# A change to a kernel

A Trainium2 kernel in raw Bass. Each change is traced through the code before it is run; then its result is given, and at the end why.

## The inputs

From the reference program:

~~~python
kernel_name = 'mk_perceiver_d1_seqx_r4_10d737'
~~~

The reference program's inputs, by name, type and shape:

~~~text
x: float32 [32, 64, 256]
ctx_1024: float32 [32, 256, 256]
mask_B_ik0: int32 [32]
L0_xattn_Wq: float32 [256, 256]
L0_xattn_Wk: float32 [256, 256]
L0_xattn_Wv: float32 [256, 256]
L0_xattn_Wo: float32 [256, 256]
L0_attn_wq: float32 [16, 64, 256]
L0_attn_wk: float32 [16, 64, 256]
L0_attn_wv: float32 [16, 64, 256]
L0_attn_wo: float32 [256, 1024]
L0_ffn_W_in: float32 [256, 1024]
L0_ffn_b_in: float32 [1024]
L0_ffn_W_out: float32 [1024, 256]
L0_ffn_b_out: float32 [256]
~~~

## The kernel

This version passes the check below. Parts that the changes do not touch are left out, as marked.

~~~python
from contextlib import ExitStack
import concourse.bass as bass
from concourse import mybir
ALU = mybir.AluOpType
ACT = mybir.ActivationFunctionType
AX = mybir.AxisListType
F32 = mybir.dt.float32
# ... lines 8 to 13 stand in the diff
H = 16
XE = D // H
E = 64
HE = H * E
FF = 1024
TOK = B * SQ
TILES = TOK // P
QUADS = TILES // 2
KC = D // P
HP = H // 2
HI, LO = 0, 1
# ... lines 25 to 27 left out
ROUND = 1.5 * 2.0 ** 23
def after(eng, sem, n):
    if isinstance(n, int) and n <= 0:
        return
    eng.wait_ge(sem, n)
def apart(eng, waited):
    eng.sem_inc(waited, 1)
def f32(ap):
    return ap.bitcast(F32)
# ... lines 37 to 42 left out
        last = pe.matmul(out, wl, xh, start=False, stop=(k == n - 1))
    return last
def build(nc, x, ctxT, xwq, xwk, xwv, xwo, awq, awk, awv, awo, w_inT, b_in, w_out, b_out, out):
    with ExitStack() as whole:
        def keep(name, shape, dt):
            return whole.enter_context(nc.sbuf_tensor(name, shape, dt))
        X = keep("X", [P, TILES, D], F32)
# ... lines 50 to 52 left out
        half = keep("half", [P, 2], F32)
        raw = keep("raw", [P, 4, KC * HE], F32)
        XN3 = raw[:, 2:4, :].rearrange("p a (t d) -> p (a t) d", d=D)
        ffn = Ffn(
            WI=keep("WIq", [P, FF // P, D], BF16),
            WO=keep("WO_ints", [P, FF // P, D], F32R),
            w_max=keep("w_max", [P, 2, FF // P], F32),
            w_scale=keep("w_scale", [P, 2, FF // P], F32),
            w_step=keep("w_step", [P, 2, FF // P], F32),
            x_tile_max=keep("x_tile_max", [P, QUADS], F32),
            XN=XN3)
        raw_in = [whole.enter_context(nc.semaphore(f"raw_in{m}")) for m in range(4)]
        cross_attention(nc, X, ident, identb, causal, half, x, ctxT, xwq, xwk, xwv, xwo,
                        raw, raw_in, (awq, awk, awv, awo))
        self_attention(nc, X, ident, identb, causal, half, raw, raw_in, ffn, w_inT, w_out)
        feed_forward(nc, X, ident, identb, half, ffn, b_in, b_out, out)
class Ffn:
    def __init__(self, **tensors):
        self.WI, self.WO = tensors["WI"], tensors["WO"]
        self.w_max, self.w_scale, self.w_step = tensors["w_max"], tensors["w_scale"], tensors["w_step"]
        self.XN, self.x_tile_max = tensors["XN"], tensors["x_tile_max"]
def statistics_of(dve, stats, mv, X, quad, stats_done, mv_done, waited):
    for t in range(2):
        dve.bn_stats(stats[:, t, :], X[:, bass.ds(2 * quad + t, 1), :].rearrange("p a d -> p (a d)")
                     ).then_inc(stats_done, 1)
    for t in range(2):
        dve.wait_ge(stats_done, 2 * quad + t + 1)
        apart(dve, waited)
        dve.bn_aggr(mv[:, t, :], stats[:, t, :]).then_inc(mv_done, 1)
def rstd_of_quad(pool, vare, rstd, mv, half, quad, mv_done, vare_done, rstd_done, waited):
    pool.wait_ge(mv_done, 2 * quad + 2)
    apart(pool, waited)
    pool.tensor_scalar(vare[:, :], mv[:, :, 1], LN_EPS, None, ALU.add).then_inc(vare_done, 1)
    pool.wait_ge(vare_done, quad + 1)
    pool.tensor_tensor(rstd[:, :], vare[:, :], half[:, :], ALU.pow).then_inc(rstd_done, 1)
def constants(pool, consts, ident, identb, causal, half):
# ... lines 89 to 98 left out
    in_turn(pool.memset(half[:, :], -0.5))
    in_turn(pool.memset(causal[:, :, :], 0.0))
    for s in range(2):
        rows = slice(64 * s, 64 * s + 64)
        in_turn(pool.affine_select(out=causal[rows], in_=causal[rows], compare_op=ALU.is_ge, fill=MASKED,
                                   base=0, pattern=[[0, HP], [-1, SQ]], channel_multiplier=1))
    assert made == CONSTS
def cross_attention(nc, X, ident, identb, causal, half, x, ctxT, xwq, xwk, xwv, xwo,
# ... lines 107 to 111 left out
    PAIRS = TILES
# ... lines 113 to 116 left out
    with ExitStack() as ctx:
        def sb(name, shape, dt):
            return ctx.enter_context(nc.sbuf_tensor(name, shape, dt))
        def ps(name, shape):
            return ctx.enter_context(nc.psum_tensor(name, shape, F32))
        def sem(name):
            return ctx.enter_context(nc.semaphore("x_" + name))
        wraw = sb("wraw", [P, 4, KC, D], F32)
        W = [sb(f"W{s}", [P, 4, KC, D], F32R) for s in "hl"]
# ... lines 126 to 159 left out
        waited = sem("waited")
# ... lines 161 to 168 left out
        oth, otl, y_done, x_done = sem("oth"), sem("otl"), sem("y"), sem("x")
# ... lines 170 to 181 left out
        def steps(eng, body):
            body(0, False)
            with eng.Fori(1, QUADS - 1) as i:
                body(i, False)
            body(QUADS - 1, True)
        def q_restacked(eng, quads):
            eng.wait_ge(qraw_pool, RESTACK // 2)
            eng.wait_ge(qraw_in, RESTACK * quads - RESTACK // 2)
        def restack_q(eng, done, r, quads_taken, groups=range(4)):
            after(eng, lo, r + 1)
            apart(eng, waited)
            after(eng, q_taken, 2 * quads_taken)
            for jj in groups:
                for u, part in enumerate((HI, LO, HI)):
                    eng.dma_start(Qraw[32 * u:32 * u + 32, jj],
                                  f32(QS[part][32 * jj:32 * jj + 32])).then_inc(done, 16)
        block = ctx.enter_context(nc.Block())
        @block.sync
        def _(sp):
# ... lines 201 to 213 left out
            def restack_k(b, r, chunks_done):
                after(sp, lo, r + 1)
                apart(sp, waited)
# ... lines 217 to 227 left out
            def body(i, last):
                p = 2 * i
                if not last:
                    restack_q(sp, qraw_in, EV0 + EV * i + 3, i + 1)
                    restack_k(0, EV0 + EV * i + 5, CHUNKS * (p + 1))
                    restack_k(1, EV0 + EV * i + 9, CHUNKS * (p + 2))
            steps(sp, body)
        @block.gpsimd
        def _(pool):
            constants(pool, consts, ident, identb, causal, half)
            def rstd_of(n):
                pool.wait_ge(ln_mv, 2 * n + 2)
                apart(pool, waited)
                pool.tensor_scalar(vare[:, :], mv[:, :, 1], LN_EPS, None, ALU.add).then_inc(ln_ve, 1)
                pool.wait_ge(ln_ve, n + 1)
                pool.tensor_tensor(rstd[:, :], vare[:, :], half[:, :], ALU.pow).then_inc(ln_rs, 1)
            def ctx_low(b, n):
                pool.wait_ge(ctx_hi, n)
                pool.tensor_tensor(CS[LO][:, :, :], CT[b][:, :, :], f32(CS[HI][:, :, :]), ALU.subtract).then_inc(ctx_lo, 1)
# ... lines 247 to 258 left out
            for u in range(4):
                rows = rows_of[32 * u:32 * u + 32, :]
                pool.memset(rows, 1.0).then_inc(rows_made, 1)
# ... lines 262 to 272 left out
            def body(i, last):
                if not (isinstance(i, int) and i == 0):
                    take_q(1, i, CHUNKS * 2 * i)
                if not last:
                    rstd_of(i + 1)
                if not last:
                    ctx_low(0, 2 * i + 3)
                    take_q(0, i + 1, CHUNKS * (2 * i + 1))
                    ctx_low(1, 2 * i + 4)
            steps(pool, body)
        @block.tensor
        def _(pe):
# ... lines 285 to 288 left out
            def project(r, k_, kind, part, pair, q_needs=None):
                after(pe, lo, r - 1)
                bank = pJ[k_ % 2]
# ... lines 292 to 344 left out
            def project_out(pair):
                pe.wait_ge(otl, pair + 1)
                after(pe, x_done, pair)
                split_matmul(pe, pY[:, :], parts(OT), weights(3)).then_inc(y_done, 1)
            pe.wait_ge(consts, CONSTS)
            for r, (kind, ahead, part) in enumerate(AHEAD):
                if kind != "X":
                    pe.wait_ge(w_lo, W_ORDER.index("QKV".index(kind)) + 1)
# ... lines 353 to 357 left out
            def body(i, last):
                first = isinstance(i, int) and i == 0
                for s in range(16):
                    if not (last and s >= 14):
                        score(i, s + 2)
                    turn(i, s)
                    if event(i, s, last):
                        r, k, kind, ahead, part = event(i, s, last)
                        project(r, k, kind, part, 2 * i + ahead, r - 1)
                    if not (first and s == 0):
                        weigh(i, s - 1, last)
                    if s == 11 or (s == 3 and not first):
                        project_out(2 * i + (s - 11) // 8)
# ... lines 371 to 380 left out
        def reused(eng, i, kind, ahead):
            if i is None:
                if kind == "K" and ahead == 1:
                    eng.wait_ge(kst_in[0], RESTACK)
                return
            if kind == "K":
                eng.wait_ge(kst_in[(ahead - 1) % 2], RESTACK * (i + (ahead + 1) // 2))
# ... lines 388 to 392 left out
        def _(act):
# ... lines 394 to 398 left out
            def high(r, k, kind, ahead, part, i):
                act.wait_ge(proj, r + 1)
                reused(act, i, kind, ahead)
                bank = pJ[k % 2]
                if kind == "V":
                    act.activation(V[ahead % 2][:, 2 * part, :], bank[:, 0:D], ACT.Copy).then_inc(hi, 1)
                else:
                    dst, how, kw = target(HI, kind, part)
                    act.activation(dst, bank[:, :].rearrange(how, **kw) if kw else bank[:, :], ACT.Copy).then_inc(hi, 1)
            def ctx_high(b, loads, proj_done):
                act.wait_ge(ctx_in[b], 16 * loads)
                after(act, proj, proj_done)
                act.activation(CS[HI][:, :, :], CT[b][:, :, :], ACT.Copy).then_inc(ctx_hi, 1)
# ... lines 412 to 418 left out
            def copy_turned(i, s):
                act.wait_ge(turned, 16 * i + s + 1)
                after(act, pv_done, 16 * i + s - 1)
                act.activation(PT[s % 2][:, :, :, :], pT[s % 2][:, :, :, :], ACT.Copy).then_inc(pt_done, 1)
            def take_even(pair):
                act.wait_ge(pv_done, CHUNKS * (pair + 1))
                act.activation(Oeven[:, :, :, :], pO[:, :, :, 0, :], ACT.Copy, scale=rows_of[:, 0:1]).then_inc(o_even, 1)
# ... lines 426 to 432 left out
            def split_w(m):
                act.wait_ge(w_in[m], 16)
                act.activation(W[HI][:, m], wraw[:, m], ACT.Copy).then_inc(w_hi, 1)
# ... lines 436 to 445 left out
            def body(i, last):
                first = isinstance(i, int) and i == 0
                for s in range(16):
                    if s == 0 and not last:
                        load_ctx(2 * i + 2, 0, 2 * i + 1)
                    if s == 2 and not last:
                        load_ctx(2 * i + 3, 1, 2 * i + 2)
                    if not (last and s == 15):
                        exps(i, s + 1)
                    if s == 9 or (s == 1 and not first):
                        take_even(2 * i + (s - 9) // 8)
                    copy_turned(i, s)
                    if event(i, s - 1, last):
                        r, k, kind, ahead, part = event(i, s - 1, last)
                        high(r, k, kind, ahead, part, i)
                    if s == 10 or (s == 2 and not first):
                        o_high(2 * i + (s - 10) // 8)
                    if s == 3 and not last:
                        ctx_high(0, i + 2, EV0 + EV * i + 3)
                    if s == 10 and not last:
                        ctx_high(1, i + 2, EV0 + EV * i + 8)
# ... lines 467 to 470 left out
        def _(dve):
            def low(r, k, kind, ahead, part, i):
                dve.wait_ge(hi, r + 1)
                reused(dve, i, kind, ahead)
                bank = pJ[k % 2]
                if kind == "V":
                    dve.tensor_copy(V[ahead % 2][:, 2 * part + 1, :], bank[:, D:2 * D]).then_inc(lo, 1)
                else:
                    dst, how, kw = target(LO, kind, part)
                    high = f32(target(HI, kind, part)[0])
                    dve.tensor_tensor(dst, bank[:, :].rearrange(how, **kw) if kw else bank[:, :], high,
                                      ALU.subtract).then_inc(lo, 1)
            def statistics(i, quad):
                for t in range(2):
                    dve.bn_stats(stats[:, t, :], X[:, bass.ds(2 * quad + t, 1), :].rearrange("p a d -> p (a d)")
                                 ).then_inc(ln_st, 1)
                for t in range(2):
                    dve.wait_ge(ln_st, 2 * quad + t + 1)
                    apart(dve, waited)
                    dve.bn_aggr(mv[:, t, :], stats[:, t, :]).then_inc(ln_mv, 1)
            def normalize(quad):
                dve.wait_ge(ln_rs, quad + 1)
                for t in range(2):
                    dve.tensor_scalar(XN[:, t, :], X[:, bass.ds(2 * quad + t, 1), :].rearrange("p a d -> p (a d)"),
                                      mv[:, t, 0:1], rstd[:, t:t + 1], ALU.subtract, ALU.mult).then_inc(ln_xn, 1)
# ... lines 496 to 498 left out
            def scale(i, s):
# ... lines 500 to 503 left out
                for t in range(2):
                    dve.tensor_scalar(Pr[s % 2][:, t, :], Pr[s % 2][:, t, :], rinv[s % 2][:, t:t + 1], None, ALU.mult
                                      ).then_inc(scaled, 1)
            def merge(pair):
                dve.wait_ge(o_even, pair + 1)
                after(dve, otl, pair)
                dve.scalar_tensor_tensor(Osum[:, :, :, :], pO[:, :, :, 1, :], rows_of[:, 1:2], Oeven[:, :, :, :],
                                         ALU.mult, ALU.add).then_inc(merged, 1)
            def o_low(pair):
                dve.wait_ge(oth, pair + 1)
                dve.tensor_tensor(OT[LO][:, :, :], Osum[:, :, :, :].rearrange("p g a q -> p g (a q)"),
                                  f32(OT[HI][:, :, :]), ALU.subtract).then_inc(otl, 1)
            def add_rows(pair):
                dve.wait_ge(y_done, pair + 1)
                rows = X[:, bass.ds(pair, 1), :].rearrange("p a d -> p (a d)")
                dve.tensor_tensor(rows, pY[:, :], rows, ALU.add).then_inc(x_done, 1)
            def split_w(n):
                m = W_ORDER[n]
                dve.wait_ge(w_hi, n + 1)
                dve.tensor_tensor(W[LO][:, m], wraw[:, m], f32(W[HI][:, m]), ALU.subtract).then_inc(w_lo, 1)
# ... lines 524 to 527 left out
            dve.tensor_tensor(CS[LO][:, :, :], CT[0][:, :, :], f32(CS[HI][:, :, :]), ALU.subtract).then_inc(ctx_lo, 1)
# ... lines 529 to 531 left out
            for r, (kind, ahead, part) in enumerate(AHEAD):
                if r == 6:
                    row_max(0, 0)
                    row_max(0, 1)
                    scale(0, 0)
                low(r, r, kind, ahead, part, None)
            dve.wait_ge(x_in, 48)
            def body(i, last):
                first = isinstance(i, int) and i == 0
                for s in range(16):
                    if s == 0 and not last:
                        statistics(i, i + 1)
                    if not (last and s >= 14):
                        row_max(i, s + 2)
                    if s == 9 or (s == 1 and not first):
                        merge(2 * i + (s - 9) // 8)
                    if not (last and s == 15):
                        scale(i, s + 1)
                    if event(i, s - 1, last):
                        r, k, kind, ahead, part = event(i, s - 1, last)
                        low(r, k, kind, ahead, part, i)
                    if s == 0 and not last:
                        normalize(i + 1)
                    if s == 10 or (s == 2 and not first):
                        o_low(2 * i + (s - 10) // 8)
                    if s == 12 or (s == 4 and not first):
                        add_rows(2 * i + (s - 12) // 8)
            steps(dve, body)
            merge(PAIRS - 1)
            o_low(PAIRS - 1)
            add_rows(PAIRS - 1)
def self_attention(nc, X, ident, identb, causal, half, raw, raw_in, ffn, w_inT, w_out):
# ... lines 564 to 570 left out
    FK = FF // P
    with ExitStack() as ctx:
        def sb(name, shape, dt):
            return ctx.enter_context(nc.sbuf_tensor("a_" + name, shape, dt))
        def ps(name, shape):
            return ctx.enter_context(nc.psum_tensor("a_" + name, shape, F32))
        def sem(name):
            return ctx.enter_context(nc.semaphore("a_" + name))
        W = [[sb(f"W{m}{s}", [P, KC, HE], F32R) for s in "hl"] for m in range(3)]
        WO = [sb(f"WO{s}", [P, HP, D], F32R) for s in "hl"]
        stats = sb("stats", [P, 2, 6], F32)
        mv = sb("mv", [P, 2, 2], F32)
        vare = sb("vare", [P, 2], F32)
        rstd = sb("rstd", [P, 2], F32)
        stats3 = sb("stats3", [P, 2, 6], F32)
        mv3 = sb("mv3", [P, 2, 2], F32)
        vare3 = sb("vare3", [P, 2], F32)
# ... lines 588 to 593 stand in the diff
        KT = sb("KT", [P, HP, 2 * P], F32)
        V = sb("V", [P, 2, HE], F32)
        rmax = sb("rmax", [P, 8], F32)
        Pr = [sb(f"Pr{s}", [P, 4, 2, SQ], F32) for s in range(4)]
        rsum = [sb(f"rsum{s}", [P, 8], F32) for s in range(4)]
        rinv = [sb(f"rinv{s}", [P, 8], F32) for s in range(4)]
        PT = [sb(f"PT{s}", [P, 4, P], F32) for s in range(2)]
        OT = [[sb(f"OT{t}{s}", [P, HP, P], F32R) for s in "hl"] for t in range(2)]
# ... lines 602 to 608 left out
        waited = sem("waited")
# ... lines 610 to 616 left out
        def o_half(s, b):
            bank = pS[s][:, :].rearrange("p (j n) -> p j n", j=4) if b else pO[s % 2][:, :, :]
            return bank[:, :, SQ * b:SQ * b + SQ]
# ... lines 620 to 623 left out
        def plan(last):
            k, work = 0, []
            for kind, s in PLAN:
                if kind in ("score", "turn", "weigh"):
                    work.append((kind, s, None))
                elif not (last and kind in ("X", "Q", "K")):
# ... lines 630 to 634 left out
        def steps(eng, body):
            body(0, False)
            with eng.Fori(1, QUADS - 1) as i:
                body(i, False)
            body(QUADS - 1, True)
        block = ctx.enter_context(nc.Block())
        @block.sync
        def _(sp):
            for n, w in enumerate((w_inT, w_out)):
                sp.wait_ge(w_lo, n + 1)
                sp.dma_start(raw[:, n, :].rearrange("p (k d) -> p k d", d=D),
                             w.rearrange("(k p) d -> p k d", p=P)).then_inc(ffn_in[n], 16)
        @block.gpsimd
        def _(pool):
            def rstd_of(n):
                rstd_of_quad(pool, vare, rstd, mv, half, n, ln_mv, ln_ve, ln_rs, waited)
            def divide(i, s):
                pool.wait_ge(inverted, 4 * i + s + 1)
                rows = Pr[s][:, :, :, :].rearrange("p j b k -> p (j b) k")
                pool.tensor_tensor(rows, rows, rinv[s][:, :].unsqueeze(2).to_broadcast([P, 8, SQ]), ALU.mult
                                   ).then_inc(weighted, 1)
            rstd_of(0)
            def body(i, last):
                if not last:
                    rstd_of(i + 1)
                if not (isinstance(i, int) and i == 0):
                    rstd_of_quad(pool, vare3, rstd3, mv3, half, i - 1, l3_mv, l3_ve, l3_rs, waited)
# ... lines 662 to 667 stand in the diff
                return [(m[HI][:, k, cols], m[LO][:, k, cols]) for k in range(m[HI].shape[1])]
            def bank_read(kind, part, quad):
                if kind == "X":
                    pe.wait_ge(xt_lo, 2 * quad + part + 1)
                elif kind == "Y":
                    pe.wait_ge(x_done, 2 * quad + part + 1)
                else:
                    pe.wait_ge(by_dve if part % 2 else by_act, COPIES * quad + "QKV".index(kind) * 2 + part // 2 + 1)
            def fill(bank, kind, part, quad):
                out = pJ[bank]
# ... lines 678 to 681 left out
                elif kind in "QK":
                    w = W["QK".index(kind)]
# ... lines 684 to 688 left out
                elif kind == "V":
# ... lines 690 to 692 left out
                else:
                    pe.wait_ge(o_lo, 2 * (4 * quad + 2 * part + 2))
                    last = split_matmul(pe, out[:, 0:D], parts(OT[part]), parts(WO))
                last.then_inc(proj, 1)
            def score(i, s):
# ... lines 698 to 701 left out
                after(pe, o_lo, 2 * (4 * i + s - 3))
                out = pS[s][:, :].rearrange("p (j b k) -> p j b k", j=4, b=2)
                pe.matmul(pS[s][:, :], identb[:, :], causal[:, :, :], start=True, stop=False, skip_group_check=True)
                for jq in range(4):
                    for b in range(2):
                        tok = slice(P * t + SQ * b, P * t + SQ * b + SQ)
                        for h2 in range(2):
                            rows = slice(E * h2, E * h2 + E)
                            last = pe.matmul(out[rows, jq, b, :], QT[rows, 4 * h + jq, tok], KT[rows, 4 * h + jq, tok],
                                             start=False, stop=True, skip_group_check=True)
# ... lines 712 to 718 left out
            def weigh(i, s):
# ... lines 720 to 724 left out
                after(pe, o_lo, 2 * (4 * i + s - 1))
                apart(pe, waited)
# ... lines 727 to 735 left out
            for k, (kind, part) in enumerate(AHEAD):
                if kind != "X":
                    pe.wait_ge(w_lo, "QK".index(kind) + 1)
# ... lines 739 to 742 left out
            def body(i, last):
                held = [("K", 2, i), ("K", 3, i)] if isinstance(i, int) and i == 0 else [("K", 3, i), ("Y", 1, i - 1)]
                for kind, s, k in plan(last):
                    if kind == "score":
                        score(i, s)
                    elif kind == "turn":
                        turn(i, s)
                    elif kind == "weigh":
                        weigh(i, s)
                    else:
                        quad = i if kind in "VY" else i + 1
                        bank_read(*held[k % 2])
                        held[k % 2] = (kind, s, quad)
                        fill(k % 2, kind, s, quad)
            steps(pe, body)
# ... lines 758 to 763 left out
        def reused(eng, i, kind, part):
            if i is None:
                return
            if kind in "QK":
                eng.wait_ge(scored, 4 * i + 4)
            else:
                after(eng, pv_done, 4 * i)
        @block.scalar
        def _(act):
            def split_w(m):
                act.wait_ge(raw_in[m], 16)
                dst = WO[HI][:, :, :].rearrange("p j d -> p (j d)") if m == 3 else W[m][HI][:, :, :].rearrange(
                    "p k n -> p (k n)")
                act.activation(dst, raw[:, m, :], ACT.Copy).then_inc(w_hi, 1)
            def x_high(r, part, bank):
                act.wait_ge(proj, r + 1)
                act.activation(XT[HI][:, part, :], pJ[bank][:, 0:2 * P], ACT.Copy).then_inc(xt_hi, 1)
            def copy(r, kind, part, bank, i):
                act.wait_ge(proj, r + 1)
                reused(act, i, kind, part)
                act.activation(target(kind, part), pJ[bank][:, :], ACT.Copy).then_inc(by_act, 1)
            def exps(i, s):
                act.wait_ge(shifted, 4 * i + s + 1)
                rows = Pr[s][:, :, :, :].rearrange("p j b k -> p (j b k)")
                act.activation(rows, rows, ACT.Exp, scale=E ** -0.5).then_inc(exped, 1)
# ... lines 789 to 793 left out
            def o_high(i, s):
                act.wait_ge(pv_done, 4 * i + s + 1)
                for b in range(2):
                    act.activation(OT[s // 2][HI][:, 4 * (s % 2):4 * (s % 2) + 4, SQ * b:SQ * b + SQ], o_half(s, b),
                                   ACT.Copy).then_inc(o_hi, 1)
# ... lines 799 to 806 left out
            def body(i, last):
                def fills(kind, part):
                    if kind == "V" or not last:
                        k = place(kind, part, last)
                        if kind == "X":
                            x_high(EV0 + EV * i + k, part, k % 2)
                        else:
                            copy(EV0 + EV * i + k, kind, part, k % 2, i)
                exps(i, 0)
                fills("V", 0)
                exps(i, 1)
                exps(i, 2)
                fills("V", 2)
                exps(i, 3)
                fills("X", 0)
                fills("X", 1)
                copy_turned(i, 0)
                fills("Q", 0)
                copy_turned(i, 1)
                o_high(i, 0)
                fills("Q", 2)
                copy_turned(i, 2)
                o_high(i, 1)
                fills("K", 0)
                copy_turned(i, 3)
                o_high(i, 2)
                fills("K", 2)
                o_high(i, 3)
            steps(act, body)
        @block.vector
        def _(dve):
            def split_w(m):
# ... lines 839 to 841 left out
                dve.tensor_tensor(low[:, :, :].rearrange(flat), raw[:, m, :],
                                  f32(high[:, :, :]).rearrange(flat), ALU.subtract).then_inc(w_lo, 1)
            def statistics(quad):
                statistics_of(dve, stats, mv, X, quad, ln_st, ln_mv, waited)
            def last_norm(quad):
                dve.wait_ge(l3_rs, quad + 1)
                for t in range(2):
                    dve.tensor_scalar(ffn.XN[:, bass.ds(2 * quad + t, 1), :].rearrange("p a d -> p (a d)"),
                                      X[:, bass.ds(2 * quad + t, 1), :].rearrange("p a d -> p (a d)"),
                                      mv3[:, t, 0:1], rstd3[:, t:t + 1], ALU.subtract, ALU.mult).then_inc(l3_xn, 1)
# ... lines 852 to 854 left out
            done = 0
            def in_turn(instruction):
# ... lines 857 to 859 left out
                dve.wait_ge(made_w, done)
            def normalize(quad):
                dve.wait_ge(ln_rs, quad + 1)
                for t in range(2):
                    dve.tensor_scalar(XN[:, t, :], X[:, bass.ds(2 * quad + t, 1), :].rearrange("p a d -> p (a d)"),
                                      mv[:, t, 0:1], rstd[:, t:t + 1], ALU.subtract, ALU.mult).then_inc(ln_xn, 1)
# ... lines 866 to 869 left out
            def copy(r, kind, part, bank, i):
                dve.wait_ge(proj, r + 1)
                reused(dve, i, kind, part)
                dve.tensor_copy(target(kind, part), pJ[bank][:, :]).then_inc(by_dve, 1)
            def shift(i, s):
# ... lines 875 to 880 left out
                dve.tensor_tensor(Pr[s][:, :, :, :].rearrange("p j b k -> p (j b) k"), scores,
                                  rmax[:, :].unsqueeze(2).to_broadcast([P, 8, SQ]), ALU.subtract).then_inc(shifted, 1)
# ... lines 883 to 888 left out
            def o_low(i, s):
                hs = slice(4 * (s % 2), 4 * (s % 2) + 4)
                for b in range(2):
                    dve.wait_ge(o_hi, 2 * (4 * i + s) + b + 1)
                    toks = slice(SQ * b, SQ * b + SQ)
                    dve.tensor_tensor(OT[s // 2][LO][:, hs, toks], o_half(s, b), f32(OT[s // 2][HI][:, hs, toks]),
                                      ALU.subtract).then_inc(o_lo, 1)
            def add_rows(r, i, t, bank):
                dve.wait_ge(proj, r + 1)
                rows = X[:, bass.ds(2 * i + t, 1), :].rearrange("p a d -> p (a d)")
                dve.tensor_tensor(rows, pJ[bank][:, 0:D], rows, ALU.add).then_inc(x_done, 1)
            def exact_quotient(q, numerator, a):
# ... lines 901 to 907 left out
                in_turn(dve.tensor_tensor(part, f32(q_hi), f32(a_hi), ALU.mult))
                in_turn(dve.tensor_scalar(left, part, -1.0, numerator, ALU.mult, ALU.add))
                for one, other in ((f32(q_hi), a_lo), (q_lo, f32(a_hi)), (q_lo, a_lo)):
                    in_turn(dve.tensor_tensor(part, one, other, ALU.mult))
                    in_turn(dve.tensor_tensor(left, left, part, ALU.subtract))
                in_turn(dve.tensor_tensor(left, left, r, ALU.mult))
                in_turn(dve.tensor_tensor(q, q, left, ALU.add))
            def rows_max(n):
                dve.wait_ge(ffn_in[n], 16)
                in_turn(dve.tensor_reduce(ffn.w_max[:, n, :], raw[:, n, :].rearrange("p (k d) -> p k d", d=D), AX.X,
                                          ALU.max, apply_absolute_value=True))
            def w_scales():
                flat = "p n f -> p (n f)"
                w_max, w_scale = ffn.w_max[:, :, :], ffn.w_scale[:, :, :]
                in_turn(dve.tensor_scalar(w_max, w_max, 1e-8, None, ALU.max))
                exact_quotient(w_scale.rearrange(flat), 127.0, w_max.rearrange(flat))
                in_turn(dve.reciprocal(ffn.w_step[:, :, :], w_scale))
            def round_w(n):
                for f in range(FK):
                    row = raw[:, n, D * f:D * f + D]
                    dve.tensor_scalar(row, row, ffn.w_scale[:, n, f:f + 1], ROUND, ALU.mult, ALU.add
                                      ).then_inc(w_rounded, 1)
                dve.wait_ge(w_rounded, FK * (n + 1))
                ints = (ffn.WI, ffn.WO)[n]
                dve.tensor_scalar(ints[:, :, :].rearrange("p k d -> p (k d)"), raw[:, n, :], -ROUND, None, ALU.add)
# ... lines 933 to 935 left out
            for r, (kind, part) in enumerate(AHEAD):
# ... lines 937 to 940 left out
                elif part % 2:
                    copy(r, kind, part, r % 2, None)
            def body(i, last):
                def fills(kind, part):
                    if kind in "VY" or not last:
# ... lines 946 to 949 left out
                        elif kind == "Y":
                            add_rows(r, i, part, k % 2)
                        else:
                            copy(r, kind, part, k % 2, i)
                first = isinstance(i, int) and i == 0
# ... lines 955 to 959 left out
                if not first:
                    statistics_of(dve, stats3, mv3, X, i - 1, l3_st, l3_mv, waited)
# ... lines 962 to 994 left out
            steps(dve, body)
def feed_forward(nc, X, ident, identb, half, ffn, b_in, b_out, out):
    G = 512
    GROUPS = TOK // G
    GT = G // P
    FK = FF // P
    with ExitStack() as ctx:
        def sb(name, shape, dt):
            return ctx.enter_context(nc.sbuf_tensor("f_" + name, shape, dt))
        def sem(name):
            return ctx.enter_context(nc.semaphore("f_" + name))
        table = sb("table", [P, 1], F32)
        bias_in = sb("bias_in", [P, FK], F32)
        bias_out = sb("bias_out", [P, D], F32)
# ... lines 1009 to 1013 left out
        XQ = sb("XQ", [P, GT, D], F32)
        h_tile_max = sb("h_tile_max", [P, FK * GROUPS], F32)
        part_max = [sb(f"part_max_{n}", [P, 1], F32) for n in "xh"]
        all_max = [sb(f"all_max_{n}", [P, 1], F32) for n in "xh"]
        a_max = [sb(f"a_max_{n}", [P, 1], F32) for n in "xh"]
        a_scale = [sb(f"a_scale_{n}", [P, 1], F32) for n in "xh"]
        a_step = [sb(f"a_step_{n}", [P, 1], F32) for n in "xh"]
        h_step = sb("h_step", [P, FK], F32)
# ... lines 1022 to 1028 stand in the diff
        HB = 4
        bi_in, bo_in = sem("bi_in"), sem("bo_in")
        in_turns = sem("in_turns")
        w_turned, w_copied = sem("w_turned"), sem("w_copied")
        waited = sem("waited")
        ln_st, ln_mv, ln_ve, ln_rs, ln_xn = sem("ln_st"), sem("ln_mv"), sem("ln_ve"), sem("ln_rs"), sem("ln_xn")
# ... lines 1035 to 1043 stand in the diff
            with eng.Fori(1, GROUPS - 1) as g:
                body(g, False)
# ... lines 1046 to 1070 stand in the diff
            pool.tensor_scalar(vare[:, :], mv[:, :, 1], LN_EPS, None, ALU.add).then_inc(ln_ve, 1)
            pool.wait_ge(ln_ve, 1)
            pool.tensor_tensor(rstd[:, :], vare[:, :], half[:, :], ALU.pow).then_inc(ln_rs, 1)
            for n in range(2):
                pool.wait_ge(g_max, 2 * n + 1)
                pool.partition_all_reduce(all_max[n][:, :], part_max[n][:, :], P, RMAX).then_inc(g_max, 1)
                if n == 0:
                    pool.wait_ge(ln_xn, 2)
                    pool.wait_ge(bo_in, 16)
                    for g in range(GROUPS):
# ... lines 1081 to 1090 stand in the diff
                for f in range(FK):
                    last = pe.transpose(bankb[:, P * f:P * f + P], ffn.WI[:, f, P * k:P * k + P], identb[:, :])
                last.then_inc(w_turned, 1)
                pe.wait_ge(w_copied, k + 1)
            def turn(g):
                pe.wait_ge(rounded, g + 1)
                after(pe, x_lo, 2 * g)
                for k in range(KC):
                    for t in range(GT):
                        last = pe.transpose(bank[HB + k][:, P * t:P * t + P], XQ[:, t, P * k:P * k + P], ident[:, :])
                    last.then_inc(x_turned, 1)
            turn(0)
            def hidden(g, last):
                pe.wait_ge(x_lo, 2 * g + 2)
                for f in range(FK):
                    n = FK * g + f
                    after(pe, gelu_done, n - HB + 1)
                    for k in range(KC):
                        for s in (HI, LO):
                            m = pe.matmul(bank[f % HB][:, :], WI[:, k, P * f:P * f + P], XT[s][:, k, tokens(g)],
                                          start=(k == 0 and s == HI), stop=(k == KC - 1 and s == LO))
                    m.then_inc(first, 1)
                    if f == 1 and not last:
# ... lines 1114 to 1130 stand in the diff
            act.activation(table[:, :], bias_in[:, 0:1], ACT.Gelu)
            for k in range(KC):
                act.wait_ge(w_turned, k + 1)
                act.activation(WI[:, k, :], bankb[:, :], ACT.Copy).then_inc(w_copied, 1)
            def x_high(g):
                for k in range(KC):
                    act.wait_ge(x_turned, KC * g + k + 1)
                    act.activation(XT[HI][:, k, tokens(g)], bank[HB + k][:, :], ACT.Copy, bias=-ROUND
                                   ).then_inc(x_hi, 1)
            x_high(0)
            act.wait_ge(scaled, 1)
            def hidden(g, last):
                for f in range(FK):
                    act.wait_ge(first, FK * g + f + 1)
                    act.activation(Hid[:, f, tokens(g)], bank[f % HB][:, :], ACT.Gelu, bias=bias_in[:, f:f + 1],
                                   scale=h_step[:, f:f + 1]).then_inc(gelu_done, 1)
                    if f == 2 and not last:
                        x_high(g + 1)
# ... lines 1149 to 1171 stand in the diff
            def in_turn(instruction):
                nonlocal done
                done += 1
                instruction.then_inc(in_turns, 1)
                dve.wait_ge(in_turns, done)
            last_tiles = range(TILES - 2, TILES)
            for t, tile_no in enumerate(last_tiles):
                dve.bn_stats(stats[:, t, :], X[:, tile_no, :]).then_inc(ln_st, 1)
# ... lines 1180 to 1183 left out
            for t, tile_no in enumerate(last_tiles):
                dve.tensor_scalar(ffn.XN[:, tile_no, :], X[:, tile_no, :], mv[:, t, 0:1], rstd[:, t:t + 1],
                                  ALU.subtract, ALU.mult).then_inc(ln_xn, 1)
            dve.wait_ge(ln_xn, 2)
            dve.tensor_reduce(ffn.x_tile_max[:, QUADS - 1:QUADS], ffn.XN[:, TILES - 2:TILES, :], AX.XY, ALU.max,
                              apply_absolute_value=True).then_inc(x_max, 1)
            def tile(T, t):
                return T[:, bass.ds(t, 1), :].rearrange("p a d -> p (a d)")
            def scale_of(n, maxima):
# ... lines 1193 to 1195 left out
                in_turn(dve.reciprocal(a_step[n][:, :], a_max[n][:, :]))
                in_turn(dve.tensor_scalar(a_scale[n][:, :], a_step[n][:, :], 32767.0, None, ALU.mult))
                in_turn(dve.reciprocal(a_step[n][:, :], a_scale[n][:, :]))
            dve.wait_ge(x_max, 1)
            scale_of(0, ffn.x_tile_max)
            dve.tensor_scalar(h_step[:, :], ffn.w_step[:, 0, :], a_step[0][:, 0:1], None, ALU.mult).then_inc(scaled, 1)
            def rounding(g):
                after(dve, x_turned, KC * g)
                dve.tensor_scalar(XQ[:, :, :], ffn.XN[:, bass.ds(GT * g, GT), :], a_scale[0][:, 0:1], ROUND, ALU.mult, ALU.add).then_inc(rounded, 1)
            def x_low(g):
                for k in range(KC):
                    dve.wait_ge(x_hi, KC * g + k + 1)
                    dve.scalar_tensor_tensor(XT[LO][:, k, tokens(g)], bank[HB + k][:, :], -ROUND,
                                             XT[HI][:, k, tokens(g)], ALU.add, ALU.subtract).then_inc(x_lo, 1)
            rounding(0)
            x_low(0)
            def hidden(g, last):
                if not last:
                    rounding(g + 1)
                for f in range(FK):
                    n = FK * g + f
                    dve.wait_ge(gelu_done, n + 1)
                    dve.tensor_reduce(h_tile_max[:, bass.ds(n, 1)], Hid[:, f, tokens(g)], AX.X, ALU.max,
                                      apply_absolute_value=True).then_inc(h_max, 1)
                    if f == 2 and not last:
                        x_low(g + 1)
            steps(dve, hidden)
            dve.wait_ge(h_max, FK * GROUPS)
# ... lines 1224 to 1254 stand in the diff
    import concourse.bacc as bacc
    from concourse.bass_utils import run_bass_kernel_spmd
    def by_model_width(w):
        return np.asarray(w).reshape(HE, D).T
    laid_out = {
        "x": np.asarray(x).reshape(TOK, D),
        "ctxT": np.asarray(ctx_1024).transpose(2, 0, 1).reshape(D, B * SK),
        "xwq": L0_xattn_Wq, "xwk": L0_xattn_Wk, "xwv": L0_xattn_Wv, "xwo": L0_xattn_Wo,
# ... lines 1263 to 1274 left out
    out = nc.dram_tensor("out", (TOK, D), F32, kind="ExternalOutput").ap()
    build(nc, **args, out=out)
    result = run_bass_kernel_spmd(nc, [arrays], core_ids=[0])
    return result.results[0]["out"].reshape(B, SQ, D)
~~~

## The check

Each version is built for the chip and then run in the instruction-level simulator with its race detector on. The run must end, and the outputs must be finite and agree with the reference within bounds. A version can fail by a data race, a semaphore race, a deadlock, NaN or inf, wrong values, a read of memory that it has not written, or a refusal by the build. The simulator fills memory that was never written with NaN and refuses most reads of bytes that still belong to an earlier tile.

## Change 1, to the kernel above

~~~diff
--- before.py
+++ after.py
@@ -8,6 +8,7 @@
 F32R = mybir.dt.float32r
 F16 = mybir.dt.float16
 BF16 = mybir.dt.bfloat16
+I16 = mybir.dt.int16
 RMAX = bass.bass_isa.ReduceOp.max
 P = 128
 B, SQ, D, SK = 32, 64, 256, 256
@@ -588,6 +589,7 @@
         rstd3 = sb("rstd3", [P, 2], F32)
         quotient = [sb(f"quotient_{n}", [P, 2 * FK], F32) for n in ("r", "a_lo", "q_lo", "left", "part")]
         quotient_high = [sb(f"quotient_{n}", [P, 2 * FK], F32R) for n in ("a_hi", "q_hi")]
+        spare = sb("spare", [P, 1], F32)
         XN = sb("XN", [P, 2, D], F32)
         XT = [sb(f"XT{s}", [P, KC, 2 * P], F32R) for s in "hl"]
         QT = sb("QT", [P, HP, 2 * P], F32)
@@ -662,6 +664,7 @@
                 for s in range(4):
                     divide(i, s)
             steps(pool, body)
+            pool.partition_all_reduce(spare[:, :], half[:, 0:1], P, RMAX)
         @block.tensor
         def _(pe):
             def parts(m, cols=slice(None)):
@@ -1022,7 +1025,7 @@
         XT = [sb(f"XT{s}", [P, KC, TOK], BF16) for s in "hl"]
         Hid = sb("Hid", [P, FK, TOK], F32)
         RING = FK
-        BY_POOL = (3, 7)
+        BY_DVE = (1, 4, 6)
         GT_ = [[sb(f"G{r}{s}", [P, G], F32R) for s in "hl"] for r in range(RING)]
         bank = [ctx.enter_context(nc.psum_tensor(f"f_bank{n}", [P, G], F32)) for n in range(7)]
         bankb = ctx.enter_context(nc.psum_tensor("f_bankb", [P, 2 * G], BF16))
@@ -1035,9 +1038,8 @@
         x_max, g_max, scaled, biased = sem("x_max"), sem("g_max"), sem("scaled"), sem("biased")
         rounded, x_turned, x_hi, x_lo = sem("rounded"), sem("x_turned"), sem("x_hi"), sem("x_lo")
         first, gelu_done, h_max = sem("first"), sem("gelu"), sem("h_max")
-        h_rounded, h_scaled, g_hi, g_lo = sem("h_rounded"), sem("h_scaled"), sem("g_hi"), sem("g_lo")
-        g_lo_pool = sem("g_lo_pool")
-        second, y_done, stored = sem("second"), sem("y"), sem("stored")
+        h_rounded, h_rounded_dve, g_hi, g_lo = sem("h_rounded"), sem("h_rounded_dve"), sem("g_hi"), sem("g_lo")
+        second, tile_done, y_done, stored = sem("second"), sem("tile_done"), sem("y"), sem("stored")
         block = ctx.enter_context(nc.Block())
         def steps(eng, body):
             body(0, False)
@@ -1046,25 +1048,25 @@
             body(GROUPS - 1, True)
         def tokens(g):
             return bass.ds(G * g, G)
-        def wait_low(eng, g, f):
-            if f in BY_POOL:
-                eng.wait_ge(g_lo_pool, len(BY_POOL) * g + BY_POOL.index(f) + 1)
+        def whole(g, f):
+            words = Hid[:, f, tokens(g)].bitcast(I16).rearrange("p (n two) -> p n two", two=2)
+            return words[:, :, 0]
+        def wait_rounded(eng, g, f):
+            earlier = sum(q in BY_DVE for q in range(f))
+            if f in BY_DVE:
+                eng.wait_ge(h_rounded_dve, len(BY_DVE) * g + earlier + 1)
             else:
-                eng.wait_ge(g_lo, (FK - len(BY_POOL)) * g + f + 1 - sum(q < f for q in BY_POOL))
-        def low_part(eng, g, f, done):
-            eng.wait_ge(g_hi, FK * g + f + 1)
-            eng.tensor_tensor(GT_[f % RING][LO][:, :], Hid[:, f, tokens(g)], f32(GT_[f % RING][HI][:, :]),
-                              ALU.subtract).then_inc(done, 1)
+                eng.wait_ge(h_rounded, (FK - len(BY_DVE)) * g + f - earlier + 1)
+        def out_tile(g, t):
+            return bank[2 * (g % 2) + t // 2][:, D * (t % 2):D * (t % 2) + D]
         @block.sync
         def _(sp):
             sp.dma_start(bias_in[:, :], b_in).then_inc(bi_in, 16)
             sp.dma_start(bias_out[:, :], b_out.partition_broadcast(P)).then_inc(bo_in, 16)
-            def body(g, last):
-                sp.wait_ge(y_done, GT * g + GT)
-                sp.dma_start(out.rearrange("(t p) d -> p t d", p=P)[:, bass.ds(GT * g, GT), :],
-                             X[:, bass.ds(GT * g, GT), :]).then_inc(stored, 16)
-            steps(sp, body)
-            sp.wait_ge(stored, 16 * GROUPS)
+            for t in range(0, TILES, 2):
+                sp.wait_ge(y_done, t + 2)
+                sp.dma_start(out.rearrange("(t p) d -> p t d", p=P)[:, t:t + 2, :], X[:, t:t + 2, :]).then_inc(stored, 16)
+            sp.wait_ge(stored, 16 * TILES // 2)
         @block.gpsimd
         def _(pool):
             pool.wait_ge(ln_mv, 2)
@@ -1081,10 +1083,6 @@
                         tiles = X[:, GT * g:GT * g + GT, :]
                         pool.tensor_tensor(tiles, tiles, bias_out[:, :].unsqueeze(1).to_broadcast([P, GT, D]),
                                            ALU.add).then_inc(biased, 1)
-            def output(g, last):
-                for f in BY_POOL:
-                    low_part(pool, g, f, g_lo_pool)
-            steps(pool, output)
         @block.tensor
         def _(pe):
             for k in range(KC):
@@ -1114,17 +1112,19 @@
                         turn(g + 1)
             steps(pe, hidden)
             pe.wait_ge(gelu_done, FK * GROUPS)
-            def output(g, last):
+            for g in range(GROUPS):
+                after(pe, y_done, GT * (g - 1))
                 for f in range(FK):
-                    wait_low(pe, g, f)
+                    pe.wait_ge(g_lo, FK * g + f + 1)
                     for t in range(GT):
-                        if f == 0:
-                            after(pe, y_done, GT * (g - 1) + t + 1)
                         for s in (HI, LO):
-                            m = pe.matmul(bank[t][:, 0:D], GT_[f % RING][s][:, P * t:P * t + P], ffn.WO[:, f, :],
-                                          start=(f == 0 and s == HI), stop=(f == FK - 1 and s == LO))
-                    m.then_inc(second, 1)
-            steps(pe, output)
+                            m = pe.matmul(out_tile(g, t), GT_[f % RING][s][:, P * t:P * t + P], ffn.WO[:, f, :],
+                                          start=(f == 0 and s == HI and t % 2 == 0), stop=(f == FK - 1 and s == LO),
+                                          skip_group_check=True)
+                        if f == FK - 1:
+                            m.then_inc(tile_done, 1)
+                    if f < FK - 1:
+                        m.then_inc(second, 1)
         @block.scalar
         def _(act):
             act.wait_ge(bi_in, 16)
@@ -1149,23 +1149,22 @@
             steps(act, hidden)
             act.wait_ge(gelu_done, FK * GROUPS)
             act.wait_ge(scaled, 2)
-            def output(g, last):
-                def rounding(g, f):
+            def rounding(n):
+                g, f = n // FK, n % FK
+                if g < GROUPS and f not in BY_DVE:
                     act.activation(Hid[:, f, tokens(g)], Hid[:, f, tokens(g)], ACT.Copy, bias=ROUND,
                                    scale=a_scale[1][:, 0:1]).then_inc(h_rounded, 1)
-                if isinstance(g, int) and g == 0:
-                    rounding(0, 0)
+            rounding(0)
+            for g in range(GROUPS):
                 for f in range(FK):
-                    if f < FK - 1:
-                        rounding(g, f + 1)
-                    elif not last:
-                        rounding(g + 1, 0)
-                    n = FK * g + f
-                    act.wait_ge(h_scaled, n + 1)
-                    after(act, second, n - RING + 1)
-                    apart(act, waited)
-                    act.activation(GT_[f % RING][HI][:, :], Hid[:, f, tokens(g)], ACT.Copy).then_inc(g_hi, 1)
-            steps(act, output)
+                    rounding(FK * g + f + 2)
+                    wait_rounded(act, g, f)
+                    if g and f < FK - 1:
+                        act.wait_ge(second, (FK - 1) * (g - 1) + f + 1)
+                    elif g:
+                        act.wait_ge(tile_done, GT * g)
+                    act.activation(GT_[f % RING][HI][:, :], whole(g, f), ACT.Copy, scale=ffn.w_step[:, 1, f:f + 1]
+                                   ).then_inc(g_hi, 1)
         @block.vector
         def _(dve):
             done = 0
@@ -1224,31 +1223,29 @@
             scale_of(1, h_tile_max)
             dve.sem_inc(scaled, 1)
             dve.wait_ge(biased, GROUPS)
-            def add_rows(g, tiles):
-                dve.wait_ge(second, FK * g + FK)
-                for t in tiles:
-                    rows = tile(X, GT * g + t)
-                    dve.scalar_tensor_tensor(rows, bank[t][:, 0:D], a_step[1][:, 0:1], rows, ALU.mult, ALU.add
-                                             ).then_inc(y_done, 1)
-            def output(g, last):
-                def weighting(g, f):
-                    dve.wait_ge(h_rounded, FK * g + f + 1)
-                    dve.tensor_scalar(Hid[:, f, tokens(g)], Hid[:, f, tokens(g)], -ROUND, ffn.w_step[:, 1, f:f + 1],
-                                      ALU.add, ALU.mult).then_inc(h_scaled, 1)
-                if isinstance(g, int) and g == 0:
-                    weighting(0, 0)
+            def rounding(n):
+                g, f = n // FK, n % FK
+                if g < GROUPS and f in BY_DVE:
+                    dve.tensor_scalar(Hid[:, f, tokens(g)], Hid[:, f, tokens(g)], a_scale[1][:, 0:1], ROUND,
+                                      ALU.mult, ALU.add).then_inc(h_rounded_dve, 1)
+            def low_part(g, f):
+                dve.wait_ge(g_hi, FK * g + f + 1)
+                dve.scalar_tensor_tensor(GT_[f % RING][LO][:, :], whole(g, f), ffn.w_step[:, 1, f:f + 1],
+                                         f32(GT_[f % RING][HI][:, :]), ALU.mult, ALU.subtract).then_inc(g_lo, 1)
+            def add_rows(g, t):
+                dve.wait_ge(tile_done, GT * g + t + 1)
+                rows = tile(X, GT * g + t)
+                dve.scalar_tensor_tensor(rows, out_tile(g, t), a_step[1][:, 0:1], rows, ALU.mult, ALU.add
+                                         ).then_inc(y_done, 1)
+            rounding(1)
+            for g in range(GROUPS):
                 for f in range(FK):
-                    if f < FK - 1:
-                        weighting(g, f + 1)
-                    elif not last:
-                        weighting(g + 1, 0)
-                    if f not in BY_POOL:
-                        low_part(dve, g, f, g_lo)
-                    if f in (1, 2) and not (isinstance(g, int) and g == 0):
-                        add_rows(g - 1, range(2 * f - 2, 2 * f))
-                if last:
-                    add_rows(g, range(GT))
-            steps(dve, output)
+                    rounding(FK * g + f + 2)
+                    low_part(g, f)
+                    if g and 1 <= f <= GT:
+                        add_rows(g - 1, f - 1)
+            for t in range(GT):
+                add_rows(GROUPS - 1, t)
 def kernel(x, ctx_1024, mask_B_ik0, L0_xattn_Wq, L0_xattn_Wk, L0_xattn_Wv, L0_xattn_Wo, L0_attn_wq, L0_attn_wk,
            L0_attn_wv, L0_attn_wo, L0_ffn_W_in, L0_ffn_b_in, L0_ffn_W_out, L0_ffn_b_out):
     import numpy as np
~~~

### Trace

1. The diff in order.
 - `I16` added.
 - `spare` [P,1] F32 added in self-attention.
 - Pool gets a `partition_all_reduce` of `half[:, 0:1]` into `spare`.
 - `BY_POOL` becomes `BY_DVE = (1, 4, 6)`.
 - Semaphores `h_scaled` and `g_lo_pool` go; `h_rounded_dve` and `tile_done` come.
 - Helpers `whole`, `wait_rounded` and `out_tile` replace `wait_low` and `low_part`. `out_tile` puts two 256-column tiles in one bank of `bank[0..3]`.
 - Stores become eight DMAs of two tiles each.
 - Pool's output loop goes.
 - PE's output loop is unrolled, with `tile_done` per tile and `second` for f < 7.
 - ACT's output loop rounds two steps ahead and reads int16.
 - DVE rounds its share, makes every low part, and adds rows per tile.

2. Sizes: TOK = 2048, TILES = 16, G = 512, GROUPS = 4, GT = 4, FK = 8, D = 256. One bank holds 512 fp32, so `out_tile` for t = 0 and t = 1 fills exactly one bank. Groups 0 and 2 use banks 0 and 1; groups 1 and 3 use banks 2 and 3.

3. `spare`: is its source written? `half` is memset by Pool in `constants`, and `rstd_of_quad` has already read it on Pool in this block. `spare` has no reader. The result therefore cannot reach an output, and the instruction needs no data from `divide`. No Pool instruction follows it in that block. `half[:, 0:1]` and `spare[:, :]` have the same [P,1] shape as the operands of the later reduction.

4. Does the int16 view hold the integer? ROUND is 1.5·2^23, bits 0x4B400000, with unit spacing of 1. Value v gives 0x4B400000 + v; v = -1 gives 0x4B3FFFFF, low half 0xFFFF, which is -1. `a_scale` is 32767 over the maximum, so v stays within int16. Index 0 of each pair is the low half. ACT forms v·w_step as HI, and DVE forms v·w_step - HI as LO. The old `-ROUND` subtraction is replaced by the low half, and the values match.

5. Who rounds? ACT takes f = 0, 2, 3, 5, 7 and DVE takes 1, 4, 6. ACT issues `rounding(0)` and DVE `rounding(1)`; then trip n issues n + 2 on both. At n = 6, `rounding(8)` is g = 1, f = 0 on ACT; at n = 31, g = 4 and nothing is issued. Waits: (0,0) needs `h_rounded` 1; (0,2) needs 2-1+1 = 2; (0,7) needs 7-3+1 = 5; (3,7) needs 20. On DVE, (0,1) needs 1, (0,6) needs 3, (3,6) needs 12. The totals are 20 and 12, as issued. ACT waits on its own semaphore before re-reading, so its same-engine read after write is covered. DVE reads its own rounded rows only after `g_hi`, which follows ACT's wait on `h_rounded_dve`.

6. May rounding overwrite Hid before the maxima are read? ACT has `act.wait_ge(scaled, 2)`, and DVE's second increment follows `dve.wait_ge(h_max, FK * GROUPS)` and `scale_of`. DVE's own first rounding comes after both. `in_turn` waits for `a_scale[1]`, the scalar it reads. The order holds.

7. Is a G buffer reused too early? For g ≥ 1 and f < 7, ACT waits `second` ≥ 7(g-1)+f+1. At (1,0) this is 1, incremented after all four tiles of (0,0); at (3,6) it is 21, the increment of (2,6). For f = 7 it waits `tile_done` ≥ 4g, all tiles of the previous group. The LO write follows `g_hi`, hence the same wait. PE waits `g_lo` = 8g+f+1, which covers both halves.

8. Can these waits close a cycle? PE waits `y_done` 4 before g = 2 and 8 before g = 3. DVE gives the first four at g = 1, f = 1..4; those need `tile_done` 1..4 from PE's group 0, which precede PE's wait. DVE's low parts for group 1 need ACT, which needs group 0's releases and, for f = 1, 4, 6, DVE's own roundings, which DVE issues two steps ahead of its low parts. No cycle. Stores wait `y_done` 2, 4, ..., 16 and the last wait is 128 = 8·16, so no partial count is trusted.

9. Accumulation in a shared bank: only t = 0 and t = 2 at f = 0, HI have `start`. For t = 0 the whole bank's bits clear and columns 0..255 are written; t = 1 HI has `start=False` and finds bits clear, so it overwrites; all later ones add. This is the Trainium skill's first idiom for two groups in a bank (PSUM — Partial Sum Buffer). Values survive, and `skip_group_check=True` is set. The banks were last read by the Gelu activations, covered by `pe.wait_ge(gelu_done, FK * GROUPS)`.

10. Evacuation: `add_rows(g, t)` waits `tile_done` ≥ 4g+t+1. PE at f = 7 runs `if f == FK - 1: m.then_inc(tile_done, 1)` inside the `t` loop. Last group, g = 3: PE finishes t = 0 in bank 2 columns 0..255, and `tile_done` becomes 13. PE's next instructions are t = 1, HI and LO, into bank 2 columns 256..511, with no wait before them. DVE, past `low_part(3, 7)`, is in `add_rows(3, 0)` waiting for 13, and reads bank 2 columns 0..255. Does anything order that read with t = 1's writes? `tile_done` 14 is waited for only by `add_rows(3, 1)`, and PE has no `y_done` wait inside the group. Nothing does. All four quadrants are involved on both sides.

11. Do disjoint columns excuse it? The Trainium skill (PSUM — Partial Sum Buffer) states that two engines in one bank × quadrant at once collide even at disjoint columns, and that the hardware does not arbitrate. So the pair is an unordered bank conflict. The same happens for t = 2 against t = 3 in bank 3.

12. Earlier groups: can DVE reach `add_rows(0, 0)` while PE is still in (0,7)? It comes after `low_part(1, 1)`, whose `g_hi` needs `second` ≥ 2, long before PE's f = 7. DVE can therefore sit waiting for `tile_done` 1 and start its read as PE writes t = 1 in bank 0. The same conflict is possible in every group. The removed code waited `second` ≥ FK·g+FK, after all tiles, with one tile per bank.

13. Remaining: DVE updates X after `biased`, and each store follows its two rows. The scalar operands are [P,1] F32, and the `scalar_tensor_tensor` inputs all start at partition 0, so quadrants agree.

14. Weighing: values, counts and progress close. The open fault is DVE reading one half of a bank while PE writes the other half, because `tile_done` counts tiles though two tiles share a bank. It first becomes possible at bank 0 in group 0, and in the last group DVE waits for exactly that moment. The forecast is a data race in the form of a PSUM bank conflict; the remaining doubt is whether the detector judges by bank or by bytes.

Verdict before the run: it fails with a data race (chance of passing: 29 in 100).

### Result

The version failed with a data race.

~~~text
PsumBankConflict: PSUM bank conflict (core 0): DVE READ(f_bank0) and the earlier PE WRITE(f_bank0) both use PSUM bank 0, partitions 0-31, and nothing orders them: the earlier instruction is PE instruction #4876 and engine DVE is only synchronized with PE instructions through #4874.
Prior Instruction I-5207 :  PE Matmult out=[dt.float32@f_bank0_set+256:[[512, 128], [1, 256]]] in=[dt.float32r@WO_ints_set+1792:[[2048, 128], [1, 256]], dt.float32r@f_G7l_set+128:[[512, 128], [1, 128]]] start_tensor_calc=False stop_tensor_calc=True tile_size=(128, 128) tile_position=(0, 0)  update:S[f_tile_done]++1
Current Instruction I-5969 : DVE TensorScalarPtr wait:S[f_tile_done]>=1 out=[dt.float32@X_set:[[4096, 128], [1, 256]]] in=[dt.float32@f_bank0_set:[[512, 128], [1, 256]], dt.float32@f_a_step_h_set:[[1, 128], [1, 1]], dt.float32@X_set:[[4096, 128], [1, 256]]] op0=AluOpType.mult reverse0=False op1=AluOpType.add reverse1=False apply_transpose=False is_tensor_scalar_addr=False is_scalar_tensor_tensor=True is_tensor_tensor_scan=False negate_second_output=False  update:S[f_y]++1
~~~

## Trying a fix

Step 10 found it. The message is its group 0 case: PE #4876 writes f_bank0+256 from f_G7l+128 (t = 1, f = 7), while DVE, waiting for f_tile_done>=1 and ordered only through #4874, reads columns 0..255 of f_bank0. The wait must cover both tiles of the bank.

~~~diff
--- before.py
+++ after.py
@@ -1234,5 +1234,5 @@
                                          f32(GT_[f % RING][HI][:, :]), ALU.mult, ALU.subtract).then_inc(g_lo, 1)
             def add_rows(g, t):
-                dve.wait_ge(tile_done, GT * g + t + 1)
+                dve.wait_ge(tile_done, GT * g + t - t % 2 + 2)
                 rows = tile(X, GT * g + t)
                 dve.scalar_tensor_tensor(rows, out_tile(g, t), a_step[1][:, 0:1], rows, ALU.mult, ALU.add
~~~

The waits become 4g+2 for t = 0, 1 and 4g+4 for t = 2, 3, so each bank is read after its last matmul. PE then writes the other bank or the next group's pair, and `y_done` guards reuse two groups later. The top count is 16, all issued, and no wait needs a later group, so no cycle arises. What remains is a fault that the early stop hid, in later groups, stores or values. Chance of passing: 90 in 100.

The patched version passed the check.

The run confirms that the check passes with every read placed after both tiles of its bank; the patched version was not run on a chip. The patch cures the fault. It gives up only the overlap of an even tile's read with the odd tile's matmuls, which was the fault itself. The banks shared by t = 2 and t = 3 are mended by the same line, and no other printed place needs mending.

## Why change 1 failed

The deciding rule, stated by the Trainium skill's page "PSUM — Partial Sum Buffer" and enforced by the check, goes by bank and quadrant, so a read has to be ordered, before or after, against every TensorE write to its bank and quadrants, whatever columns the two touch. Here nothing makes PE wait between the tiles of a bank, so the read has to follow the last of them. Before the change, `dve.wait_ge(second, FK * g + FK)` held every read until the group's matmuls were done.

A chip would be harmed too when the accesses overlap: the skill page reports `PSUM_COLLISION` and wrong read data for TensorE writes against VectorE reads at disjoint columns. Not run on a chip.

The trace in hindsight. Steps 10 to 12 decided it, and they hold. The counts hold on recount: 20 and 12 roundings, `second` 21 at (3,6), stores 128. The doubt in step 14, whether the detector judges by bank or by bytes, is settled: by bank, since it reported disjoint columns. Step 6 rested on `scale_of`, which is printed only in part, and on the feed-forward `in_turn`, which is printed in full. The patched version supports the closed steps 4, 5, 7, 8 and 9 in the simulator only.

To carry over. When a change packs two output tiles into one PSUM bank and signals each tile separately, check that the read of one tile is ordered against the TensorE writes of the other tile wherever they share a quadrant: either the reader waits for both tiles, or PE waits for the read before it writes the other tile.
